# A change to a kernel

A Trainium2 kernel in raw Bass. Each change is traced through the code before it is run; then its result is given, and at the end why.

## The inputs

From the reference program:

~~~python
kernel_name = 'mk_conv_preact_d4_conv_nchw16_r4_77368a'
~~~

The reference program's inputs, by name, type and shape:

~~~text
x: float32 [8, 16, 128, 128]
L0_conv_w_experts: float32 [3, 16, 16, 3, 3]
L0_conv_bias: float32 [16]
L0_conv_fc_w: float32 [3, 16]
L0_conv_fc_b: float32 [3]
L1_conv_weight: float32 [16, 1, 3, 3]
L3_conv_w1: float32 [64, 128]
L3_conv_w2: float32 [64, 64]
L3_conv_w3: float32 [64, 64]
L3_conv_w4: float32 [64, 64]
L3_conv_w5: float32 [64, 64]
~~~

## The kernel

This version passes the check below. Parts that the changes do not touch are left out, as marked.

~~~python
from contextlib import ExitStack
import numpy as np
import concourse.bass as bass
from concourse import mybir
F32 = mybir.dt.float32
ALU = mybir.AluOpType
ACT = mybir.ActivationFunctionType
AX = mybir.AxisListType
B, C, H, W = 8, 16, 128, 128
R = 8
K = H // R
P = R * C
N = K * W
Q = 4
KB = K // Q
CH = KB * W
EXPERTS = 3
HID = 64
M = P // 32
BOX = 17
RAD = BOX // 2
PITCH = W + BOX
EPS = 1e-5
HALO = 6 * C
LAYERS = 4
CONSTS = {}
def _constants():
    r, c = np.divmod(np.arange(P), C)
    dr = r[None, :] - r[:, None]
    same = c[None, :] == c[:, None]
    hk = np.arange(P) % (2 * C)
    below, hc = np.divmod(hk, C)
    edge = np.where(below, R - 1, 0)[:, None]
    early = [("group", (c[None, :] // 2 == c[:, None] // 2) / (2 * R)),
             ("neg_group", (c[None, :] // 2 == c[:, None] // 2) / (-2.0 * R)),
             ("chan", same / R),
             ("neg_half", np.full((P, 1), -0.5)),
             ("tap_mask", np.stack([np.arange(R)[None, :] == r[:, None] - kh + 1 for kh in range(3)], 1)),
             ("halo_mask", edge == np.arange(R)[None, :])]
    channel = [("ones", np.ones((C, P))), ("spread", np.arange(C)[:, None] == c[None, :])]
    for n in range(6):
        h = np.arange(HALO)[None, :]
        channel.append((f"spread_halo{n}", (h // C == n) & (h % C == np.arange(C)[:, None])))
    late = [("ident", np.eye(P)), ("one", np.ones((P, 1)))]
    for kh in range(3):
        late.append((f"tap{kh}", same & (dr == 1 - kh)))
    late.append(("halo_tap", (hc[:, None] == c[None, :]) & (edge == r[None, :])))
    late += [("box_above", same & (dr <= 0)), ("box_own", same), ("box_below", same & (dr >= 0))]
    late += [("near_own", same & (abs(dr) <= 1)),
             ("near_above", (same & (dr == 1 - R))[:, 0:32]),
             ("near_below", (same & (dr == R - 1))[:, P - 32:P])]
    o = np.arange(P) % HID
    late.append(("fold", (o // 32 * 8 + o % 8)[:, None] == np.arange(C)[None, :]))
    tables = []
    for n, parts in enumerate((early, channel, late)):
        at, cols = 0, []
        for name, m in parts:
# ... lines 58 to 60 left out
            cols.append(m)
            at += m.shape[1]
        tables.append(np.concatenate(cols, axis=1))
    return tables
def build(nc, x, w_experts, conv_bias, fc_w, fc_b, w_depth, w1, w2, w3, w4, w5, con_early, con_channel, con_late, out):
    with ExitStack() as ctx:
        def sb(name, shape):
            return ctx.enter_context(nc.sbuf_tensor(name, shape, F32))
        def pb(name, shape):
            return ctx.enter_context(nc.psum_tensor(name, shape, F32))
        def sem(name):
            return ctx.enter_context(nc.semaphore(name))
        tables = [sb(f"con{n}", list(a.shape)) for n, a in enumerate((con_early, con_channel, con_late))]
        def const(name, rows=None):
            table, at, n = CONSTS[name]
            return tables[table][0:rows or tables[table].shape[0], at:at + n]
        xs = sb("xs", [P, B * N])
        y0 = sb("y0", [P, K, W + 2])
        y1 = sb("y1", [P, K, W + 2])
        y2 = sb("y2", [P, K * PITCH + BOX])
        y3 = sb("y3", [P, K, W + 2])
        halo0 = sb("halo0", [HALO, K, W])
        halo1 = sb("halo1", [HALO, K, W])
        rowbox = sb("rowbox", [P, K + 2, PITCH])
        pairsum = sb("pairsum", [P, K, W])
        rownear = sb("rownear", [P, K + 2, W])
        near = sb("near", [P, N])
        u = sb("u", [P, M, CH])
        g = sb("g", [P, M, CH])
        wc_in = sb("wc_in", [C, EXPERTS * C, 9])
        wd_in = sb("wd_in", [C, 9])
        bias_in = sb("bias_in", [C, 1])
        fcb_in = sb("fcb_in", [1, EXPERTS])
        wc = sb("wc", [P, EXPERTS, C, 9])
        wh = sb("wh", [HALO, EXPERTS, C])
        wmix = sb("wmix", [P, 2, C * 9])
# ... lines 97 to 103 left out
        th1 = sb("th1", [HALO, P])
        bias0 = sb("bias0", [P, 1])
        fcT = sb("fcT", [C, EXPERTS])
        fcb = sb("fcb", [P, EXPERTS])
        w1raw = sb("w1raw", [P, P])
        w1eff = sb("w1eff", [P, C])
        wnat = sb("wnat", [P, M + 3, P])
        wT = sb("wT", [P, M + 3, P])
        w5raw = sb("w5raw", [HID, 2, HID])
        w5T = sb("w5T", [P, 32])
        s_row = sb("s_row", [P, 4])
        k_row = sb("k_row", [P, 3])
        n_row = sb("n_row", [P, 4])
# ... lines 117 to 131 left out
        s_early = sem("s_early")
        s_channel = sem("s_channel")
        s_late = sem("s_late")
        s_weights = sem("s_weights")
        x_loaded = sem("x_loaded")
        zeroed = sem("zeroed")
# ... lines 138 to 142 left out
        norm_step = [sem(f"norm_step{k}") for k in range(4)]
        y0_written = sem("y0_written")
        y1_written = sem("y1_written")
        y2_written = sem("y2_written")
        y3_written = sem("y3_written")
        box_rows = sem("box_rows")
        near_rows = sem("near_rows")
        halo0_in = sem("halo0_in")
        halo1_in = sem("halo1_in")
        conv_mm = [sem(f"conv_mm{k}") for k in range(4)]
        conv_evac = [sem(f"conv_evac{k}") for k in range(4)]
        route_step = sem("route_step")
        logits_mm = sem("logits_mm")
        route_exp = sem("route_exp")
# ... lines 157 to 159 left out
        z_mm = sem("z_mm")
        relu_done = sem("relu_done")
# ... lines 162 to 168 left out
        ov = out.rearrange("b c (k r) w -> b r c k w", r=R)
        def sample(i, j=None):
            if j is None:
                return xs[:, bass.ds(i * N, N)]
            return xs[:, bass.ds(i * N + j * CH, CH)]
        def blocks(t, j):
            return t[:, j * KB:(j + 1) * KB, :]
        STAT = Q + 5
        NORM = 2
        ROUTE = 6
        MIX = 6
        SPREAD = 6
        HALO0 = 12 * 16
        HALO1 = 6 * 16
        LOAD = 16
        def zn(j, q, l, m):
            return j * (Q * LAYERS * M) + (q * LAYERS + l) * M + m + 1
        CLIP = ()
        CLIP_LAST = (0, 2)
        def clips(j):
            return CLIP_LAST if isinstance(j, int) and j == B - 1 else CLIP
        def clip_n(j, q, l, m):
            c = clips(j)
            return j * (Q * LAYERS * len(CLIP)) + (q * LAYERS + l) * len(c) + c.index(m) + 1
        def relu_n(j, q, l, m):
            c = [a for a in range(M) if a not in clips(j)]
            return j * (Q * LAYERS * (M - len(CLIP))) + (q * LAYERS + l) * len(c) + c.index(m) + 1
        LAYER = (0, 2, 1, 3)
        AHEAD = (1, 0, 1, 0)
        def part_before(t, p):
            if p:
                return t - 1, p - 1
            return None if isinstance(t, int) and t == 1 else (t - 2, Q - 1)
        NEXT = {0: 1, 1: 2, 2: 3}
        def work(t, p, early, late):
            k, i = LAYER[p], t + AHEAD[p]
            return (k, i) if (early if AHEAD[p] else late) else None
        def before(t, p, early, late):
            if p == 0:
                return None if isinstance(t, int) and t < 0 else (1, 0) if isinstance(t, int) and t == 0 else (3, t - 1)
            for q in range(p - 1, -1, -1):
                if work(t, q, early, late):
                    return work(t, q, early, late)
            return (3, t - 1)
        def rounds(eng, one):
            one(-1, True, False, False, True)
            one(0, True, True, False, True)
            one(1, True, True, True, True)
            with eng.Fori(2, B - 2) as t:
                one(t, True, True, True, True)
            one(B - 2, True, True, True, False)
            one(B - 1, False, True, True, False)
            one(B, False, False, True, False)
        def spread(eng, i):
            eng.wait_ge(mix_step, i * MIX + MIX)
            mixed = wmix[:, 0, :].rearrange("p (o a b) -> p a b o", a=3, b=3)
            mask = const("tap_mask").rearrange("p (a r) -> p a r", a=3)
            for kh in range(3):
                for kw in range(3):
                    ins = eng.tensor_tensor(
                        tpart[:, kh, kw, :].rearrange("p (r o) -> p r o", o=C),
                        mixed[:, kh, kw, :].unsqueeze(1).to_broadcast([P, R, C]),
                        mask[:, kh, :].unsqueeze(2).to_broadcast([P, R, C]), ALU.mult)
                ins.then_inc(spread_step, 1)
            eng.tensor_tensor(th0[:, :].rearrange("p (r o) -> p r o", o=C),
                               whmix[:, 0, :].unsqueeze(1).to_broadcast([HALO, R, C]),
                               const("halo_mask", HALO).unsqueeze(2).to_broadcast([HALO, R, C]), ALU.mult).then_inc(spread_step, 1)
            eng.wait_ge(spread_step, i * SPREAD + 3)
            eng.tensor_tensor(t0[:, :, :], tpart[:, 0, :, :], tpart[:, 1, :, :], ALU.add).then_inc(spread_step, 1)
            eng.wait_ge(spread_step, i * SPREAD + 5)
            eng.tensor_tensor(t0[:, :, :], t0[:, :, :], tpart[:, 2, :, :], ALU.add).then_inc(spread_step, 1)
        block = ctx.enter_context(nc.Block())
        @block.sync
        def _(sp):
            def load(i):
                sp.dma_start(xs[:, bass.ds(i * N, N)].rearrange("p (k w) -> p k w", w=W), xv[i]).then_inc(x_loaded, 16)
            load(0)
            sp.dma_start(tables[0][:, :], con_early).then_inc(s_early, 16)
            def halos0(i):
                sp.wait_ge(y0_written, 3 * i + 3)
                for kw in range(3):
                    a, b = kw * 2 * C, (kw * 2 + 1) * C
                    for dst, rows in ((halo0[a:a + C, 1:K], y0[(R - 1) * C:P, 0:K - 1, kw:kw + W]),
                                      (halo0[a:a + C, 0:1], y0[C:2 * C, 0:1, kw:kw + W]),
                                      (halo0[b:b + C, 0:K - 1], y0[0:C, 1:K, kw:kw + W]),
                                      (halo0[b:b + C, K - 1:K], y0[(R - 2) * C:(R - 1) * C, K - 1:K, kw:kw + W])):
                        sp.dma_start(dst, rows).then_inc(halo0_in, 16)
            def halos1(i):
                sp.wait_ge(y1_written, i + 1)
                for kw in range(3):
                    a, b = kw * 2 * C, (kw * 2 + 1) * C
                    for dst, rows in ((halo1[a:a + C, 1:K], y1[(R - 1) * C:P, 0:K - 1, kw:kw + W]),
                                      (halo1[b:b + C, 0:K - 1], y1[0:C, 1:K, kw:kw + W])):
                        sp.dma_start(dst, rows).then_inc(halo1_in, 16)
            def store(j):
                sp.wait_ge(out_evac, Q * j + Q)
                sp.dma_start(ov[j] if isinstance(j, int) else ov[bass.ds(j, 1)].rearrange("b r c k w -> (b r) c k w"),
                             xs[:, bass.ds(j * N, N)].rearrange("p (k w) -> p k w", w=W)).then_inc(out_stored, 16)
            def one(t, early, late, mlp, more):
                if early:
                    halos1(t + 1)
                if more:
                    halos0(t + 2)
                if isinstance(t, int) and t < 1:
                    for i in range(2 + 3 * (t + 1), 5 + 3 * (t + 1)):
                        sp.wait_ge(x_loaded, LOAD * i)
                        load(i)
                if mlp:
                    store(t - 1)
            sp.dma_start(tables[2][:, :], con_late).then_inc(s_late, 16)
            halos0(0)
            sp.wait_ge(zeroed, 3)
            sp.wait_ge(x_loaded, LOAD)
            load(1)
            rounds(sp, one)
            sp.wait_ge(out_stored, B * LOAD)
        @block.gpsimd
        def _(pool):
            pool.memset(wnat[:, :, :], 0.0).then_inc(zeroed, 1)
            pool.memset(w5T[:, :], 0.0).then_inc(zeroed, 1)
            pool.memset(halo1[:, :, :], 0.0).then_inc(zeroed, 1)
            for t in (y1, y3):
                pool.memset(t[:, :, 0:1], 0.0).then_inc(zeroed, 1)
                pool.memset(t[:, :, W + 1:W + 2], 0.0).then_inc(zeroed, 1)
            pool.memset(y2[:, :], 0.0).then_inc(zeroed, 1)
            for t in (rowbox, rownear):
                pool.memset(t[:, 0, :], 0.0).then_inc(zeroed, 1)
                pool.memset(t[:, K + 1, :], 0.0).then_inc(zeroed, 1)
            pool.wait_ge(zeroed, 12)
            pool.wait_ge(s_early, 16)
            def scales(i, k):
                pool.wait_ge(stat_step[k], i * STAT + STAT)
                pool.tensor_tensor(st[k][:, 0:1], nv[k][:, 1:2], const("neg_half"), ALU.pow).then_inc(norm_step[k], 1)
                pool.wait_ge(norm_step[k], i * NORM + 1)
                pool.tensor_tensor(st[k][:, 1:2], gs[k][:, 2:3], st[k][:, 0:1], ALU.mult).then_inc(norm_step[k], 1)
            def one(t, early, late, mlp, more):
                if more:
                    scales(t + 2, 0)
                if early:
                    scales(t + 1, 1)
                if late:
                    scales(t, 3)
                if more:
                    spread(pool, t + 2)
                if early:
                    scales(t + 1, 2)
            scales(0, 0)
            rounds(pool, one)
        @block.scalar
        def _(act):
            act.dma_start(tables[1][:, :], con_channel).then_inc(s_channel, 16)
            with nc.allow_non_contiguous_dma(reason="small weights, once"):
                act.dma_start(wc_in[:, :, :], w_experts.rearrange("n o c a b -> c (n o) (a b)")).then_inc(s_channel, 16)
                act.dma_start(wd_in[:, :], w_depth.rearrange("c z a b -> c (z a b)")).then_inc(s_channel, 16)
                act.dma_start(bias_in[:, :], conv_bias.rearrange("(c z) -> c z", z=1)).then_inc(s_channel, 16)
                act.dma_start(fcT[:, :], fc_w.rearrange("n c -> c n")).then_inc(s_channel, 16)
            act.dma_start(fcb_in[:, :], fc_b.rearrange("(z n) -> z n", z=1)).then_inc(s_channel, 16)
            for p in range(2):
                act.dma_start(w1raw[p * HID:(p + 1) * HID, :], w1).then_inc(s_weights, 16)
                act.dma_start(w5raw[:, p, :], w5).then_inc(s_weights, 16)
            act.wait_ge(zeroed, 1)
            for p in range(2):
                for l, w in enumerate((w2, w3, w4)):
                    act.dma_start(wnat[p * HID:(p + 1) * HID, M + l, p * HID:(p + 1) * HID], w).then_inc(s_weights, 16)
            def normal0(i):
                act.wait_ge(norm_step[0], i * NORM + NORM)
                act.activation(y0[:, :, 1:W + 1], sample(i).rearrange("p (k w) -> p k w", w=W), ACT.Identity,
                               bias=st[0][:, 1:2], scale=st[0][:, 0:1]).then_inc(y0_written, 1)
                act.wait_ge(y0_written, 3 * i + 1)
                act.copy(y0[:, :, 0:1], y0[:, :, 2:3]).then_inc(y0_written, 1)
                act.copy(y0[:, :, W + 1:W + 2], y0[:, :, W - 1:W]).then_inc(y0_written, 1)
            def normal1(i):
                act.wait_ge(norm_step[1], i * NORM + NORM)
                act.activation(y1[:, :, 1:W + 1], sample(i).rearrange("p (k w) -> p k w", w=W), ACT.Abs,
                               bias=st[1][:, 1:2], scale=st[1][:, 0:1]).then_inc(y1_written, 1)
            def softmax_exp(i):
                act.wait_ge(route_step, i * ROUTE + 4)
                act.activation(ex[:, 0:EXPERTS], logit[:, :], ACT.Exp, bias=nmax[:, 0:1],
                               accum_out=ex[:, EXPERTS:EXPERTS + 1]).then_inc(route_exp, 1)
            def elu(j, q, l):
                def relu(m):
                    act.wait_ge(z_mm, zn(j, q, l, m))
                    act.activation(u[:, m, :], pz[:, m, :], ACT.Relu, scale=-1.0,
                                   bias=s_row[:, l - 1:l] if l else 0.0).then_inc(relu_done, 1)
                def exp(m):
                    if m in clips(j):
                        act.wait_ge(clip_done, clip_n(j, q, l, m))
                        act.activation(u[:, m, :], u[:, m, :], ACT.Exp).then_inc(exp_done, 1)
                    else:
                        act.wait_ge(relu_done, relu_n(j, q, l, m))
                        act.activation(u[:, m, :], u[:, m, :], ACT.Exp, scale=-1.0).then_inc(exp_done, 1)
                if clips(j):
                    relu(1)
                    exp(0)
                    exp(1)
                    exp(2)
                    relu(3)
                    exp(3)
                else:
                    relu(0)
                    for m in range(1, M):
                        relu(m)
                        exp(m - 1)
                    exp(M - 1)
            def one(t, early, late, mlp, more):
                for p in range(4):
                    for l in range(LAYERS):
                        if mlp:
                            elu(t - 1, p, l)
                        if p == 1 and l == 1 and early:
                            normal1(t + 1)
                        if p == 1 and l == 2 and more:
                            softmax_exp(t + 2)
                        if p == 2 and l == 0 and more:
                            normal0(t + 2)
            normal0(0)
            softmax_exp(0)
            rounds(act, one)
        @block.tensor
        def _(pe):
            def group_sums(i, k):
                pe.wait_ge(stat_step[k], i * STAT + Q + 2)
                pe.matmul(psm[:, 0:2], const("group"), ms[k][:, :], start=True, stop=True)
                last = pe.matmul(psm[:, 2:3], const("neg_group"), ms[k][:, 0:1], start=True, stop=True)
                if k == 0:
                    last = pe.matmul(psm[:, 3:4], const("chan"), ms[k][:, 0:1], start=True, stop=True)
                last.then_inc(sums_mm[k], 1)
            def logits(i):
                pe.wait_ge(route_step, i * ROUTE + 2)
                pe.matmul(psm[:, 8:8 + EXPERTS], const("ones", C), fcp[:, :], start=True, stop=True).then_inc(logits_mm, 1)
            def conv_chunk(i, k, j, last_conv):
                o = pc[:, j % 2, :]
                if j >= 2:
                    pe.wait_ge(conv_evac[k], Q * i + j - 1)
                elif last_conv:
                    pe.wait_ge(conv_evac[last_conv[0]], Q * last_conv[1] + j + 3)
                if k == 0:
                    if j == 0:
                        pe.wait_ge(y0_written, 3 * i + 3)
                        pe.wait_ge(spread_step, SPREAD * i + SPREAD)
                    for kw in range(3):
                        pe.matmul(o, t0[:, kw, :], blocks(y0, j)[:, :, kw:kw + W], start=kw == 0, stop=False)
                    if j == 0:
                        pe.wait_ge(halo0_in, HALO0 * i + HALO0)
                    last = pe.matmul(o, th0[:, :], blocks(halo0, j), start=False, stop=True)
                elif k == 1:
                    if j == 0:
                        if isinstance(i, int) and i == 0:
                            pe.wait_ge(setup_dve, SETUP_DVE)
                        pe.wait_ge(y1_written, i + 1)
                    for kw in range(3):
                        pe.matmul(o, t1[:, kw, :], blocks(y1, j)[:, :, kw:kw + W], start=kw == 0, stop=False)
                    if j == 0:
                        pe.wait_ge(halo1_in, HALO1 * i + HALO1)
                    last = pe.matmul(o, th1[:, :], blocks(halo1, j), start=False, stop=True)
                elif k == 2:
                    pe.wait_ge(box_rows, Q * i + min(j + 2, Q))
                    for d, name in enumerate(("box_above", "box_own", "box_below")):
                        last = pe.matmul(o, const(name), rowbox[:, j * KB + d:(j + 1) * KB + d, RAD:RAD + W],
                                         start=d == 0, stop=d == 2)
                else:
                    if j == 0:
                        pe.wait_ge(near_rows, 2 * i + 2)
                    pe.matmul(o, const("near_own"), rownear[:, j * KB + 1:(j + 1) * KB + 1, :], start=True, stop=True)
                    pe.matmul(o[0:32], const("near_above"), rownear[:, j * KB:(j + 1) * KB, :], start=False, stop=True,
                              skip_group_check=True)
                    last = pe.matmul(o[P - 32:P], const("near_below"), rownear[:, j * KB + 2:(j + 1) * KB + 2, :],
                                     start=False, stop=True, skip_group_check=True)
                last.then_inc(conv_mm[k], 1)
            def layer(j, q, l):
                for m in range(M):
                    if l == 0:
                        if q > 0:
                            pe.wait_ge(g_written, zn(j, q - 1, LAYERS - 1, m))
                        elif not (isinstance(j, int) and j == 0):
                            pe.wait_ge(g_written, zn(j - 1, Q - 1, LAYERS - 1, m))
                        if m == 0:
                            pe.wait_ge(conv_evac[3], Q * j + q + 1)
                        pe.matmul(pz[:, m, :], wT[:, m, :], near[:, q * CH:(q + 1) * CH],
                                  start=True, stop=True).then_inc(z_mm, 1)
                    else:
                        pe.wait_ge(g_written, zn(j, q, l - 1, m))
                        pe.matmul(pz[:, m, :], wT[:, M + l - 1, :], g[:, m, :],
                                  start=True, stop=True).then_inc(z_mm, 1)
            def last_layer(j, q):
                pe.wait_ge(g_written, zn(j, q, LAYERS - 1, M - 1))
                for m in range(M):
                    last = pe.matmul(po[32 * m:32 * m + 32, :], w5T[:, :], g[:, m, :],
                                     start=True, stop=True)
                last.then_inc(out_mm, 1)
            def one(t, early, late, mlp, more):
                for p in range(4):
                    conv = work(t, p, early, late)
                    prev = work(t, p - 1, early, late) if p else None
                    for l in range(LAYERS):
                        if mlp:
                            layer(t - 1, p, l)
                            if l == 0 and part_before(t, p):
                                last_layer(*part_before(t, p))
                        if l == 0 and prev and prev[0] != 3:
                            group_sums(prev[1], NEXT[prev[0]])
                        if p == 0 and l == 2 and more:
                            group_sums(t + 2, 0)
                        if p == 1 and l == 1 and more:
                            logits(t + 2)
                        if conv:
                            conv_chunk(conv[1], conv[0], l, before(t, p, early, late))
            def spread_channels():
                pe.wait_ge(s_channel, 16 * N_CHANNEL_DMA)
                pe.matmul(pc[:, 0, 0:EXPERTS * C * 9], const("spread", C), wc_in[:, :, :].rearrange("c n t -> c (n t)"),
                          start=True, stop=True)
# ... lines 480 to 485 left out
                for n, tap in enumerate(taps):
                    last = pe.matmul(pc[0:HALO, 1, 100:101], const(f"spread_halo{n}", C), wd_in[:, tap:tap + 1], start=n == 0, stop=n == 5)
                last.then_inc(setup_pe, 1)
            pe.wait_ge(s_early, 16)
            group_sums(0, 0)
            spread_channels()
            pe.wait_ge(s_late, 16)
            pe.wait_ge(setup_dve, 2)
            for n in range(M + 3):
                last = pe.transpose(pz[:, :, :].rearrange("p a n -> p (a n)")[:, n * P:(n + 1) * P], wnat[:, n, :], const("ident"))
            last.then_inc(setup_pe, 1)
            pe.matmul(po[:, 16:16 + C], w5raw[:, :, :].rearrange("k p c -> k (p c)"), const("fold", HID),
                      start=True, stop=True).then_inc(setup_pe, 1)
            logits(0)
            pe.wait_ge(setup_dve, 6)
            for l in range(3):
                pe.matmul(po[:, 64 + l:65 + l], wT[:, M + l, :], const("one"), start=True, stop=True)
            for m in range(M):
                last = pe.matmul(po[32 * m:32 * m + 32, 67:68], w5T[:, :], const("one"), start=True, stop=True)
            last.then_inc(setup_pe, 1)
            rounds(pe, one)
            last_layer(B - 1, Q - 1)
        @block.vector
        def _(dve):
            def setup_natural():
                dve.wait_ge(s_weights, 16 * N_WEIGHT_DMA)
                dve.wait_ge(zeroed, 2)
                dve.tensor_reduce(w1eff[:, :], w1raw[:, :].rearrange("p (c e) -> p c e", e=8), AX.X, ALU.add).then_inc(setup_dve, 1)
                dve.wait_ge(setup_dve, 1)
# ... lines 515 to 519 left out
            def setup_channels():
                dve.wait_ge(setup_pe, 1)
                dve.tensor_copy(wc[:, :, :, :].rearrange("p n o t -> p (n o t)"), pc[:, 0, 0:EXPERTS * C * 9])
                dve.tensor_copy(wd[:, :], pc[:, 0, 500:509])
                dve.tensor_copy(bias0[:, :], pc[:, 0, 510:511])
                dve.tensor_copy(fcb[:, :], pc[:, 0, 440:440 + EXPERTS])
                dve.tensor_copy(wh[:, :, :].rearrange("p n o -> p (n o)"), pc[0:HALO, 1, 0:EXPERTS * C])
                dve.tensor_copy(wdh[:, :], pc[0:HALO, 1, 100:101]).then_inc(setup_dve, 1)
# ... lines 528 to 535 left out
            def setup_depthwise():
                dve.wait_ge(setup_pe, 4)
                dve.tensor_copy(s_row[:, :], po[:, 64:68]).then_inc(setup_dve, 1)
                dve.wait_ge(setup_dve, 7)
                dve.tensor_scalar(k_row[:, 0:3], s_row[:, 0:3], -1.0, 1.0, ALU.mult, ALU.add).then_inc(setup_dve, 1)
                dve.tensor_scalar(n_row[:, :], s_row[:, :], -1.0, None, ALU.mult).then_inc(setup_dve, 1)
                dve.wait_ge(s_late, 16)
                for kh in range(3):
                    for kw in range(3):
                        if kh:
                            dve.wait_ge(setup_dve, 7 + 3 * kh + kw)
                            dve.scalar_tensor_tensor(out=t1[:, kw, :], in0=const(f"tap{kh}"), scalar=wd[:, 3 * kh + kw:3 * kh + kw + 1],
                                                     in1=t1[:, kw, :], op0=ALU.mult, op1=ALU.add).then_inc(setup_dve, 1)
                        else:
                            dve.tensor_scalar(t1[:, kw, :], const("tap0"), wd[:, kw:kw + 1], None, ALU.mult).then_inc(setup_dve, 1)
                dve.tensor_scalar(th1[:, :], const("halo_tap", HALO), wdh[:, 0:1], None, ALU.mult).then_inc(setup_dve, 1)
# ... lines 552 to 559 left out
            def merge_stats(i, k):
                dve.wait_ge(stat_step[k], i * STAT + Q)
                dve.nop(nofuse=True)
                dve.bn_aggr(ms[k][:, :], bn[k][:, :, :].rearrange("p q s -> p (q s)")).then_inc(stat_step[k], 1)
                dve.wait_ge(stat_step[k], i * STAT + Q + 1)
                dve.scalar_tensor_tensor(out=ms[k][:, 1:2], in0=ms[k][:, 0:1], scalar=ms[k][:, 0:1], in1=ms[k][:, 1:2],
                                         op0=ALU.mult, op1=ALU.add).then_inc(stat_step[k], 1)
            def group_var(i, k):
# ... lines 568 to 571 left out
                dve.scalar_tensor_tensor(out=nv[k][:, 0:1], in0=gs[k][:, 0:1], scalar=gs[k][:, 0:1], in1=gs[k][:, 1:2],
                                         op0=ALU.mult, op1=ALU.subtract).then_inc(stat_step[k], 1)
                dve.wait_ge(stat_step[k], i * STAT + Q + 4)
                dve.tensor_scalar(nv[k][:, 1:2], nv[k][:, 0:1], -1.0, EPS, ALU.mult, ALU.add).then_inc(stat_step[k], 1)
            def pool_features(i):
                dve.wait_ge(norm_step[0], i * NORM + NORM)
                dve.tensor_scalar(pooled[:, :], gs[0][0:C, 3:4], st[0][0:C, 0:1], st[0][0:C, 1:2], ALU.mult, ALU.add).then_inc(route_step, 1)
                dve.wait_ge(route_step, i * ROUTE + 1)
                dve.tensor_scalar(fcp[:, :], fcT[:, :], pooled[:, 0:1], None, ALU.mult).then_inc(route_step, 1)
            def softmax_in(i):
                dve.wait_ge(logits_mm, i + 1)
                dve.tensor_tensor(logit[:, :], psm[:, 8:8 + EXPERTS], fcb[:, :], ALU.add).then_inc(route_step, 1)
                dve.wait_ge(route_step, i * ROUTE + 3)
                dve.tensor_reduce(nmax[:, :], logit[:, :], AX.X, ALU.max, negate=True).then_inc(route_step, 1)
            def mix(i):
                n = MIX * i
                dve.wait_ge(route_exp, i + 1)
                dve.reciprocal(nmax[:, :], ex[:, EXPERTS:EXPERTS + 1]).then_inc(route_step, 1)
                dve.wait_ge(route_step, i * ROUTE + 5)
                dve.tensor_scalar(route[:, :], ex[:, 0:EXPERTS], nmax[:, 0:1], None, ALU.mult).then_inc(route_step, 1)
                dve.wait_ge(route_step, i * ROUTE + 6)
                src = [wc[:, e, :, :].rearrange("p o t -> p (o t)") for e in range(EXPERTS)]
                srch = [wh[:, e, :] for e in range(EXPERTS)]
                dve.tensor_scalar(wmix[:, 0, :], src[0], route[:, 0:1], None, ALU.mult).then_inc(mix_step, 1)
                dve.tensor_scalar(whmix[:, 0, :], srch[0], route[0:HALO, 0:1], None, ALU.mult).then_inc(mix_step, 1)
                for e in range(1, EXPERTS):
                    dve.wait_ge(mix_step, n + 2 * e)
                    dve.scalar_tensor_tensor(out=wmix[:, e % 2, :], in0=src[e], scalar=route[:, e:e + 1],
                                             in1=wmix[:, (e + 1) % 2, :], op0=ALU.mult, op1=ALU.add).then_inc(mix_step, 1)
                    dve.scalar_tensor_tensor(out=whmix[:, e % 2, :], in0=srch[e], scalar=route[0:HALO, e:e + 1],
                                             in1=whmix[:, (e + 1) % 2, :], op0=ALU.mult, op1=ALU.add).then_inc(mix_step, 1)
            def evacuate(i, k, c):
                dve.wait_ge(conv_mm[k], Q * i + c + 1)
                o = pc[:, c % 2, :]
                if k == 0:
# ... lines 607 to 617 left out
            def elu(j, q, l):
                def clip(m):
                    dve.wait_ge(z_mm, zn(j, q, l, m))
                    dve.tensor_scalar(u[:, m, :], pz[:, m, :], n_row[:, l - 1:l] if l else 0.0, 0.0,
                                      ALU.add, ALU.min).then_inc(clip_done, 1)
                def join(m):
                    dve.wait_ge(exp_done, zn(j, q, l, m))
                    dve.scalar_tensor_tensor(out=g[:, m, :], in0=pz[:, m, :], scalar=k_row[:, l - 1:l] if l else 1.0,
                                             in1=u[:, m, :], op0=ALU.add, op1=ALU.max).then_inc(g_written, 1)
                if clips(j):
                    clip(0)
                join(0)
                if clips(j):
                    clip(2)
                for m in range(1, M):
                    join(m)
            def output(j, q):
                dve.wait_ge(out_mm, Q * j + q + 1)
                dve.scalar_tensor_tensor(out=sample(j, q), in0=po[:, :], scalar=n_row[:, 3:4], in1=sample(j, q),
                                         op0=ALU.add, op1=ALU.add).then_inc(out_evac, 1)
            def normal2(i):
                dve.wait_ge(norm_step[2], i * NORM + NORM)
                rows = y2[:, BOX:BOX + K * PITCH].rearrange("p (k w) -> p k w", w=PITCH)[:, :, 0:W]
                dve.tensor_scalar(rows, sample(i).rearrange("p (k w) -> p k w", w=W), st[2][:, 0:1], st[2][:, 1:2],
                                  ALU.mult, ALU.add).then_inc(y2_written, 1)
            def box_scan(i, c):
                if c == 0:
                    dve.wait_ge(y2_written, i + 1)
                rb = rowbox[:, 1:K + 1, :].rearrange("p k w -> p (k w)")
                n = KB * PITCH
                dve.tensor_tensor_scan(rb[:, c * n:(c + 1) * n], y2[:, c * n + BOX:(c + 1) * n + BOX],
                                       y2[:, c * n:(c + 1) * n], 0.0, ALU.add, ALU.subtract).then_inc(box_rows, 1)
            def normal3(i):
                dve.wait_ge(norm_step[3], i * NORM + NORM)
                dve.tensor_scalar(y3[:, :, 1:W + 1], sample(i).rearrange("p (k w) -> p k w", w=W), st[3][:, 0:1],
                                  st[3][:, 1:2], ALU.mult, ALU.add).then_inc(y3_written, 1)
            def near_pairs(i):
                dve.wait_ge(y3_written, i + 1)
                dve.tensor_tensor(pairsum[:, :, :], y3[:, :, 0:W], y3[:, :, 1:W + 1], ALU.add).then_inc(near_rows, 1)
            def near_triples(i):
                dve.wait_ge(near_rows, 2 * i + 1)
                dve.tensor_tensor(rownear[:, 1:K + 1, :], pairsum[:, :, :], y3[:, :, 2:W + 2], ALU.add).then_inc(near_rows, 1)
            def one(t, early, late, mlp, more):
                for p in range(4):
                    conv = work(t, p, early, late)
                    prev = work(t, p - 1, early, late) if p else None
                    for l in range(LAYERS):
                        if mlp:
                            if l == 0 and part_before(t, p):
                                output(*part_before(t, p))
                            elu(t - 1, p, l)
                        if l == 0 and prev and prev[0] != 3:
                            group_var(prev[1], NEXT[prev[0]])
                        if more:
                            if p == 0 and l < 2:
                                chunk_stats(t + 2, 0, 2 * l)
                                chunk_stats(t + 2, 0, 2 * l + 1)
                                if l == 1:
                                    merge_stats(t + 2, 0)
                            if p == 0 and l == 3:
                                group_var(t + 2, 0)
                            if p == 1 and l == 0:
                                pool_features(t + 2)
                            if p == 1 and l == 2:
                                softmax_in(t + 2)
                            if p == 2 and l == 0:
                                mix(t + 2)
                        if p == 2 and late:
                            if l == 1:
                                normal3(t)
                            if l == 2:
                                near_pairs(t)
                            if l == 3:
                                near_triples(t)
                        if p == 3 and early:
                            if l == 1:
                                normal2(t + 1)
                            if l >= 2:
                                box_scan(t + 1, 2 * l - 4)
                                box_scan(t + 1, 2 * l - 3)
                        if conv:
                            k, i = conv
                            evacuate(i, k, l)
                            if k < 3:
                                chunk_stats(i, k + 1, l)
                    if conv and conv[0] < 3:
                        merge_stats(conv[1], conv[0] + 1)
# ... lines 705 to 710 left out
            pool_features(0)
            setup_transposed()
            softmax_in(0)
            mix(0)
            spread(dve, 0)
            setup_depthwise()
            rounds(dve, one)
            output(B - 1, Q - 1)
SETUP_DVE = 9 + 9 + 1
N_CHANNEL_DMA = 6
N_WEIGHT_DMA = 4 + 6
_INS = ["x", "L0_conv_w_experts", "L0_conv_bias", "L0_conv_fc_w", "L0_conv_fc_b", "L1_conv_weight",
        "L3_conv_w1", "L3_conv_w2", "L3_conv_w3", "L3_conv_w4", "L3_conv_w5"]
def kernel(**inputs):
# ... lines 725 to 730 left out
    for name, a in given.items():
        arrays[f"in_{name}_dram"] = a
        args.append(nc.dram_tensor(f"in_{name}_dram", a.shape, mybir.dt.from_np(a.dtype), kind="ExternalInput").ap())
    args.append(nc.dram_tensor("out_0_dram", (B, C, H, W), F32, kind="ExternalOutput").ap())
# ... lines 735 to 738 left out
~~~

## The check

Each version is built for the chip and then run in the instruction-level simulator with its race detector on. The run must end, and the outputs must be finite and agree with the reference within bounds. A version can fail by a data race, a semaphore race, a deadlock, NaN or inf, wrong values, a read of memory that it has not written, or a refusal by the build. The simulator fills memory that was never written with NaN and refuses most reads of bytes that still belong to an earlier tile.

## Change 1, to the kernel above

~~~diff
--- before.py
+++ after.py
@@ -3,6 +3,7 @@
 import concourse.bass as bass
 from concourse import mybir
 F32 = mybir.dt.float32
+F32R = mybir.dt.float32r
 ALU = mybir.AluOpType
 ACT = mybir.ActivationFunctionType
 AX = mybir.AxisListType
@@ -46,9 +47,8 @@
         late.append((f"tap{kh}", same & (dr == 1 - kh)))
     late.append(("halo_tap", (hc[:, None] == c[None, :]) & (edge == r[None, :])))
     late += [("box_above", same & (dr <= 0)), ("box_own", same), ("box_below", same & (dr >= 0))]
-    late += [("near_own", same & (abs(dr) <= 1)),
-             ("near_above", (same & (dr == 1 - R))[:, 0:32]),
-             ("near_below", (same & (dr == R - 1))[:, P - 32:P])]
+    late += [("near_above", same & (dr == 1 - R)), ("near_own", same & (abs(dr) <= 1)),
+             ("near_below", same & (dr == R - 1))]
     o = np.arange(P) % HID
     late.append(("fold", (o // 32 * 8 + o % 8)[:, None] == np.arange(C)[None, :]))
     tables = []
@@ -64,13 +64,12 @@
     return tables
 def build(nc, x, w_experts, conv_bias, fc_w, fc_b, w_depth, w1, w2, w3, w4, w5, con_early, con_channel, con_late, out):
     with ExitStack() as ctx:
-        def sb(name, shape):
-            return ctx.enter_context(nc.sbuf_tensor(name, shape, F32))
+        def sb(name, shape, dtype=F32):
+            return ctx.enter_context(nc.sbuf_tensor(name, shape, dtype))
         def pb(name, shape):
             return ctx.enter_context(nc.psum_tensor(name, shape, F32))
         def sem(name):
             return ctx.enter_context(nc.semaphore(name))
-        tables = [sb(f"con{n}", list(a.shape)) for n, a in enumerate((con_early, con_channel, con_late))]
         def const(name, rows=None):
             table, at, n = CONSTS[name]
             return tables[table][0:rows or tables[table].shape[0], at:at + n]
@@ -81,12 +80,21 @@
         y3 = sb("y3", [P, K, W + 2])
         halo0 = sb("halo0", [HALO, K, W])
         halo1 = sb("halo1", [HALO, K, W])
-        rowbox = sb("rowbox", [P, K + 2, PITCH])
-        pairsum = sb("pairsum", [P, K, W])
-        rownear = sb("rownear", [P, K + 2, W])
+        box_sum = sb("box_sum", [P, 2, KB * PITCH])
+        box_part = [sb(f"box_part{n}", [P, K + 2, W], F32R) for n in range(2)]
+        near_sum = sb("near_sum", [P, 2, KB, W])
+        near_part = [sb(f"near_part{n}", [P, K + 2, W], F32R) for n in range(2)]
+        box_mat = sb("box_mat", [P, 3, P], F32R)
+        near_mat = sb("near_mat", [P, 3, P], F32R)
         near = sb("near", [P, N])
         u = sb("u", [P, M, CH])
         g = sb("g", [P, M, CH])
+        u_flat = u[:, :, :].rearrange("p m n -> p (m n)")
+        g_flat = g[:, :, :].rearrange("p m n -> p (m n)")
+        con0 = sb("con0", list(con_early.shape))
+        NAT = (M + 3) * P
+        tables = [con0[:, :], u_flat[0:C, NAT:NAT + con_channel.shape[1]], g_flat[:, 0:con_late.shape[1]]]
+        wnat = u_flat[:, 0:NAT].rearrange("p (m n) -> p m n", n=P)
         wc_in = sb("wc_in", [C, EXPERTS * C, 9])
         wd_in = sb("wd_in", [C, 9])
         bias_in = sb("bias_in", [C, 1])
@@ -107,7 +115,6 @@
         fcb = sb("fcb", [P, EXPERTS])
         w1raw = sb("w1raw", [P, P])
         w1eff = sb("w1eff", [P, C])
-        wnat = sb("wnat", [P, M + 3, P])
         wT = sb("wT", [P, M + 3, P])
         w5raw = sb("w5raw", [HID, 2, HID])
         w5T = sb("w5T", [P, 32])
@@ -146,7 +153,13 @@
         y2_written = sem("y2_written")
         y3_written = sem("y3_written")
         box_rows = sem("box_rows")
+        box_high = sem("box_high")
+        box_low = sem("box_low")
+        near_pairs_done = sem("near_pairs_done")
         near_rows = sem("near_rows")
+        near_high = sem("near_high")
+        near_low = sem("near_low")
+        matrices = sem("matrices")
         halo0_in = sem("halo0_in")
         halo1_in = sem("halo1_in")
         conv_mm = [sem(f"conv_mm{k}") for k in range(4)]
@@ -173,6 +186,10 @@
             return xs[:, bass.ds(i * N + j * CH, CH)]
         def blocks(t, j):
             return t[:, j * KB:(j + 1) * KB, :]
+        def own_rows(t, c):
+            return t[:, 1 + c * KB:1 + (c + 1) * KB, :]
+        def box_chunk(c):
+            return box_sum[:, c % 2, :].rearrange("p (k w) -> p k w", w=PITCH)[:, :, RAD:RAD + W]
         STAT = Q + 5
         NORM = 2
         ROUTE = 6
@@ -243,7 +260,7 @@
             def load(i):
                 sp.dma_start(xs[:, bass.ds(i * N, N)].rearrange("p (k w) -> p k w", w=W), xv[i]).then_inc(x_loaded, 16)
             load(0)
-            sp.dma_start(tables[0][:, :], con_early).then_inc(s_early, 16)
+            sp.dma_start(tables[0], con_early).then_inc(s_early, 16)
             def halos0(i):
                 sp.wait_ge(y0_written, 3 * i + 3)
                 for kw in range(3):
@@ -275,7 +292,7 @@
                         load(i)
                 if mlp:
                     store(t - 1)
-            sp.dma_start(tables[2][:, :], con_late).then_inc(s_late, 16)
+            sp.dma_start(tables[2], con_late).then_inc(s_late, 16)
             halos0(0)
             sp.wait_ge(zeroed, 3)
             sp.wait_ge(x_loaded, LOAD)
@@ -291,32 +308,45 @@
                 pool.memset(t[:, :, 0:1], 0.0).then_inc(zeroed, 1)
                 pool.memset(t[:, :, W + 1:W + 2], 0.0).then_inc(zeroed, 1)
             pool.memset(y2[:, :], 0.0).then_inc(zeroed, 1)
-            for t in (rowbox, rownear):
-                pool.memset(t[:, 0, :], 0.0).then_inc(zeroed, 1)
-                pool.memset(t[:, K + 1, :], 0.0).then_inc(zeroed, 1)
-            pool.wait_ge(zeroed, 12)
+            for t in (*box_part, *near_part):
+                pool.memset(t[:, 0, :].bitcast(F32), 0.0).then_inc(zeroed, 1)
+                pool.memset(t[:, K + 1, :].bitcast(F32), 0.0).then_inc(zeroed, 1)
+            pool.wait_ge(zeroed, 16)
             pool.wait_ge(s_early, 16)
             def scales(i, k):
                 pool.wait_ge(stat_step[k], i * STAT + STAT)
                 pool.tensor_tensor(st[k][:, 0:1], nv[k][:, 1:2], const("neg_half"), ALU.pow).then_inc(norm_step[k], 1)
                 pool.wait_ge(norm_step[k], i * NORM + 1)
                 pool.tensor_tensor(st[k][:, 1:2], gs[k][:, 2:3], st[k][:, 0:1], ALU.mult).then_inc(norm_step[k], 1)
+            def lower_box(i, c):
+                pool.wait_ge(box_high, Q * i + c + 1)
+                pool.tensor_tensor(own_rows(box_part[1], c), box_chunk(c), own_rows(box_part[0], c), ALU.subtract).then_inc(box_low, 1)
+            def lower_near(i, c):
+                pool.wait_ge(near_high, Q * i + c + 1)
+                pool.tensor_tensor(own_rows(near_part[1], c), near_sum[:, c % 2], own_rows(near_part[0], c), ALU.subtract).then_inc(near_low, 1)
             def one(t, early, late, mlp, more):
+                if late:
+                    lower_box(t, 2)
+                    lower_box(t, 3)
                 if more:
                     scales(t + 2, 0)
                 if early:
                     scales(t + 1, 1)
                 if late:
                     scales(t, 3)
+                    for c in range(Q):
+                        lower_near(t, c)
                 if more:
                     spread(pool, t + 2)
                 if early:
                     scales(t + 1, 2)
+                    lower_box(t + 1, 0)
+                    lower_box(t + 1, 1)
             scales(0, 0)
             rounds(pool, one)
         @block.scalar
         def _(act):
-            act.dma_start(tables[1][:, :], con_channel).then_inc(s_channel, 16)
+            act.dma_start(tables[1], con_channel).then_inc(s_channel, 16)
             with nc.allow_non_contiguous_dma(reason="small weights, once"):
                 act.dma_start(wc_in[:, :, :], w_experts.rearrange("n o c a b -> c (n o) (a b)")).then_inc(s_channel, 16)
                 act.dma_start(wd_in[:, :], w_depth.rearrange("c z a b -> c (z a b)")).then_inc(s_channel, 16)
@@ -341,6 +371,16 @@
                 act.wait_ge(norm_step[1], i * NORM + NORM)
                 act.activation(y1[:, :, 1:W + 1], sample(i).rearrange("p (k w) -> p k w", w=W), ACT.Abs,
                                bias=st[1][:, 1:2], scale=st[1][:, 0:1]).then_inc(y1_written, 1)
+            def round_box(i, c):
+                act.wait_ge(box_rows, Q * i + c + 1)
+                if c == 0 and not (isinstance(i, int) and i == 0):
+                    act.wait_ge(conv_mm[2], Q * i)
+                act.copy(own_rows(box_part[0], c), box_chunk(c)).then_inc(box_high, 1)
+            def round_near(i, c):
+                act.wait_ge(near_rows, Q * i + c + 1)
+                if c == 0 and not (isinstance(i, int) and i == 0):
+                    act.wait_ge(conv_mm[3], Q * i)
+                act.copy(own_rows(near_part[0], c), near_sum[:, c % 2]).then_inc(near_high, 1)
             def softmax_exp(i):
                 act.wait_ge(route_step, i * ROUTE + 4)
                 act.activation(ex[:, 0:EXPERTS], logit[:, :], ACT.Exp, bias=nmax[:, 0:1],
@@ -375,12 +415,24 @@
                     for l in range(LAYERS):
                         if mlp:
                             elu(t - 1, p, l)
+                        if p == 0 and l == 0 and late:
+                            round_box(t, 2)
+                            round_box(t, 3)
                         if p == 1 and l == 1 and early:
                             normal1(t + 1)
                         if p == 1 and l == 2 and more:
                             softmax_exp(t + 2)
                         if p == 2 and l == 0 and more:
                             normal0(t + 2)
+                        if p == 2 and l == 3 and late:
+                            round_near(t, 0)
+                            round_near(t, 1)
+                        if p == 3 and l == 0 and late:
+                            round_near(t, 2)
+                            round_near(t, 3)
+                        if p == 3 and l == 3 and early:
+                            round_box(t + 1, 0)
+                            round_box(t + 1, 1)
             normal0(0)
             softmax_exp(0)
             rounds(act, one)
@@ -396,6 +448,12 @@
             def logits(i):
                 pe.wait_ge(route_step, i * ROUTE + 2)
                 pe.matmul(psm[:, 8:8 + EXPERTS], const("ones", C), fcp[:, :], start=True, stop=True).then_inc(logits_mm, 1)
+            def banded(o, mats, parts, j):
+                for d in range(3):
+                    for n in range(2):
+                        last = pe.matmul(o, mats[:, d, :], parts[n][:, j * KB + d:(j + 1) * KB + d, :],
+                                         start=d == 0 and n == 0, stop=d == 2 and n == 1)
+                return last
             def conv_chunk(i, k, j, last_conv):
                 o = pc[:, j % 2, :]
                 if j >= 2:
@@ -422,18 +480,15 @@
                         pe.wait_ge(halo1_in, HALO1 * i + HALO1)
                     last = pe.matmul(o, th1[:, :], blocks(halo1, j), start=False, stop=True)
                 elif k == 2:
-                    pe.wait_ge(box_rows, Q * i + min(j + 2, Q))
-                    for d, name in enumerate(("box_above", "box_own", "box_below")):
-                        last = pe.matmul(o, const(name), rowbox[:, j * KB + d:(j + 1) * KB + d, RAD:RAD + W],
-                                         start=d == 0, stop=d == 2)
+                    pe.wait_ge(box_low, Q * i + min(j + 2, Q))
+                    if isinstance(i, int) and i == 0 and j == 0:
+                        pe.wait_ge(matrices, 1)
+                    last = banded(o, box_mat, box_part, j)
                 else:
-                    if j == 0:
-                        pe.wait_ge(near_rows, 2 * i + 2)
-                    pe.matmul(o, const("near_own"), rownear[:, j * KB + 1:(j + 1) * KB + 1, :], start=True, stop=True)
-                    pe.matmul(o[0:32], const("near_above"), rownear[:, j * KB:(j + 1) * KB, :], start=False, stop=True,
-                              skip_group_check=True)
-                    last = pe.matmul(o[P - 32:P], const("near_below"), rownear[:, j * KB + 2:(j + 1) * KB + 2, :],
-                                     start=False, stop=True, skip_group_check=True)
+                    pe.wait_ge(near_low, Q * i + min(j + 2, Q))
+                    if isinstance(i, int) and i == 0 and j == 0:
+                        pe.wait_ge(matrices, 2)
+                    last = banded(o, near_mat, near_part, j)
                 last.then_inc(conv_mm[k], 1)
             def layer(j, q, l):
                 for m in range(M):
@@ -643,20 +698,24 @@
             def box_scan(i, c):
                 if c == 0:
                     dve.wait_ge(y2_written, i + 1)
-                rb = rowbox[:, 1:K + 1, :].rearrange("p k w -> p (k w)")
+                if c >= 2:
+                    dve.wait_ge(box_low, Q * i + c - 1)
                 n = KB * PITCH
-                dve.tensor_tensor_scan(rb[:, c * n:(c + 1) * n], y2[:, c * n + BOX:(c + 1) * n + BOX],
+                dve.tensor_tensor_scan(box_sum[:, c % 2, :], y2[:, c * n + BOX:(c + 1) * n + BOX],
                                        y2[:, c * n:(c + 1) * n], 0.0, ALU.add, ALU.subtract).then_inc(box_rows, 1)
             def normal3(i):
                 dve.wait_ge(norm_step[3], i * NORM + NORM)
                 dve.tensor_scalar(y3[:, :, 1:W + 1], sample(i).rearrange("p (k w) -> p k w", w=W), st[3][:, 0:1],
                                   st[3][:, 1:2], ALU.mult, ALU.add).then_inc(y3_written, 1)
-            def near_pairs(i):
-                dve.wait_ge(y3_written, i + 1)
-                dve.tensor_tensor(pairsum[:, :, :], y3[:, :, 0:W], y3[:, :, 1:W + 1], ALU.add).then_inc(near_rows, 1)
-            def near_triples(i):
-                dve.wait_ge(near_rows, 2 * i + 1)
-                dve.tensor_tensor(rownear[:, 1:K + 1, :], pairsum[:, :, :], y3[:, :, 2:W + 2], ALU.add).then_inc(near_rows, 1)
+            def near_sums(i, c):
+                if c == 0:
+                    dve.wait_ge(y3_written, i + 1)
+                if c >= 2:
+                    dve.wait_ge(near_low, Q * i + c - 1)
+                y = blocks(y3, c)
+                dve.tensor_tensor(near_sum[:, c % 2], y[:, :, 0:W], y[:, :, 1:W + 1], ALU.add).then_inc(near_pairs_done, 1)
+                dve.wait_ge(near_pairs_done, Q * i + c + 1)
+                dve.tensor_tensor(near_sum[:, c % 2], near_sum[:, c % 2], y[:, :, 2:W + 2], ALU.add).then_inc(near_rows, 1)
             def one(t, early, late, mlp, more):
                 for p in range(4):
                     conv = work(t, p, early, late)
@@ -685,10 +744,9 @@
                         if p == 2 and late:
                             if l == 1:
                                 normal3(t)
-                            if l == 2:
-                                near_pairs(t)
-                            if l == 3:
-                                near_triples(t)
+                            if l >= 2:
+                                near_sums(t, 2 * l - 4)
+                                near_sums(t, 2 * l - 3)
                         if p == 3 and early:
                             if l == 1:
                                 normal2(t + 1)
@@ -714,6 +772,12 @@
             mix(0)
             spread(dve, 0)
             setup_depthwise()
+            for d, side in enumerate(("above", "own", "below")):
+                last = dve.tensor_copy(box_mat[:, d, :], const(f"box_{side}"))
+            last.then_inc(matrices, 1)
+            for d, side in enumerate(("above", "own", "below")):
+                last = dve.tensor_copy(near_mat[:, d, :], const(f"near_{side}"))
+            last.then_inc(matrices, 1)
             rounds(dve, one)
             output(B - 1, Q - 1)
 SETUP_DVE = 9 + 9 + 1
~~~

### Trace

1. The diff in order.
   - `F32R` is added. `near_above` and `near_below` become full P-wide matrices in the late table.
   - `sb` takes a dtype. The three table tensors go: con0 stays its own tensor, `tables[1]` becomes a slice of `u`, `tables[2]` a slice of `g`, and `wnat` a slice of `u`.
   - `rowbox`, `pairsum` and `rownear` go. `box_sum`, `box_part`, `near_sum`, `near_part`, `box_mat` and `near_mat` arrive.
   - Semaphores `box_high`, `box_low`, `near_pairs_done`, `near_high`, `near_low` and `matrices` arrive, with helpers `own_rows` and `box_chunk`.
   - Pool: eight edge memsets, `zeroed` target 16, `lower_box`, `lower_near`.
   - ACT: `round_box`, `round_near`. PE: `banded`, with new waits for k=2 and k=3.
   - DVE: scans into `box_sum`, `near_sums` in four chunks, six matrix copies.

2. Sizes of the aliases. CH = 4*128 = 512 and M = 4, so `u` and `g` have 2048 columns. NAT = 7*128 = 896. The channel table is 128 + 128 + 6*96 = 832 wide, ending at 1728. The late table is 128+1+384+128+384+384+16 = 1425 wide. Both fit, and `wnat` (0..895) is disjoint from the channel table (896..1727), so the Pool memset and the `con_channel` DMA do not overlap.

3. Space. Growth: new tensors 4640+18432+4096+18432+3072 = 48672 bytes; removed rowbox 10440, pairsum 8192, rownear 9216, wnat 3584, con1 3328 and old con2 4932 = 39692. The net is +8980 bytes. The visible large tensors, with tpart, t0, t1 and th0 inferred from their views, come to about 209500 bytes against about 212,800 usable (the Trainium skill's SBUF page gives about 208 KiB). Some small declarations are left out, so the exact total cannot be formed. The printed lines show no overflow.

4. `zeroed`: wnat, w5T and halo1 give 3; y1 and y3 edges give 4; y2 gives 1; four parts times two edge rows give 8. The sum is 16, as waited.

5. Box handshake. Is `box_sum` slot 0 reused early? Scan c=2 waits `box_low >= Q*i + 1`, so chunk 0 has been read by ACT (`box_high`) and Pool. For scan c=0 of the next sample, DVE has already passed `conv_mm[2]` of the previous sample in `evacuate`, and PE waited `box_low` Q*i+4 there. `box_part[0]` is rewritten after `act.wait_ge(conv_mm[2], Q * i)`, and Pool's write to `box_part[1]` follows through `box_high`. PE chunk j reads rows up to (j+1)*4+1, one row of chunk j+1, matched by `min(j + 2, Q)`. Ordered.

6. Near handshake. DVE issues chunks 0,1 at p=2,l=2 and chunks 2,3 at l=3. Chunk 2 waits `near_low` Q*i+1. That needs ACT's `round_near(t, 0)` at p=2,l=3 after `elu(t-1, 2, 3)`; DVE's own `elu` for that layer stands before `near_sums` in its stream. The pair sum and triple sum are separated by `near_pairs_done`. No cycle.

7. Box cycle question. DVE scan 2 at p=3,l=3 waits for ACT `round_box(t+1, 0)` at the same point, after `elu(t-1,3,3)`. DVE's joins for that layer precede the scan. Pool reaches `lower_box(t+1,0)` after `scales(t+1,2)`, whose statistics come from p=3,l=0, and after `lower_near(t,3)`, fed by ACT at p=3,l=0. Chunks 2,3 are rounded at p=0,l=0 of the next round, and PE needs them at p=1. No deadlock.

8. Matrices. `box_mat` and `near_mat` are written by DVE after `s_late`, and PE waits `matrices` 1 and 2 at sample 0. Part edge rows are zeroed on Pool before its first `box_low`. The operands of `banded` are all F32R; 512 fp32 columns fill one bank, within the PSUM rule. The Trainium skill does not say how the builder treats a mixed F32/F32R subtraction on Pool, so this gives no finding.

9. Who still reads the late table in `g` when the MLP starts? Its printed users are `ident`, `fold` and `one` on PE during setup, taps and copies on DVE during setup. DVE waited `setup_pe` 4 before `setup_depthwise`, and the first join writes `g` in round t=1. No late constant is read in a round now, because `banded` uses the matrices. That alias ends in time.

10. Who still reads the channel table in `u`? `spread` and `spread_halo` are setup only. `ones` is first in `channel`, so it lies at `u_flat[0:16, 896:1024]`, inside `u[:, 1, :]` (columns 512..1023). Its printed reader is `logits`: `pe.matmul(psm[:, 8:8 + EXPERTS], const("ones", C), fcp[:, :], ...)`. That is called in `rounds` too: `if p == 1 and l == 1 and more: logits(t + 2)`. The diff does not change it.

11. Run the rounds. t=-1 calls logits(1) and t=0 calls logits(2); both have mlp False, so ACT has not written `u` and the ones survive. At t=1, mlp and more are True. By p=1,l=1, ACT has run elu for sample 0, p=0 and has written `u[:, 1, :]` with relu and exp results. Nothing reloads the ones, so logits(3) multiplies by ELU intermediates.

12. Is that read even ordered against the writes? PE issues `layer(0, 1, 1)`, four matmuls, then logits(3). ACT's `relu(1)` for the same layer waits only `z_mm >= zn(0,1,1,1)`, which the second of those matmuls gives, and writes `u[:, 1, :]`; `exp(1)` writes it again. PE's logits waits `route_step >= 3*6 + 2`, from `pool_features(3)` at DVE p=1,l=0, before the joins of l=1. No wait on `relu_done` or `exp_done` stands before the matmul, and ACT waits on no `logits_mm` before the relu. Thus PE's read and ACT's writes of partitions 0..15, columns 896..1023 are unordered. The same pair recurs for every t from 1 to B-3.

13. `wnat` in `u[:, 0:2, :]` is read by the setup transposes only. ACT's first relu waits on a `z_mm` from a PE matmul issued after them, so this sibling alias closes.

14. Weighing. Handshakes and setup lifetimes close. The unretired `ones` constant does not: it is overwritten before logits(3), and the access is also unordered against ACT. The values would be wrong as well, but the race detector should meet the PE read against the ACT write during the run, before any comparison of outputs. The forecast is a data race on `u`.

Verdict before the run: it fails with a data race (chance of passing: 4 in 100).

### Result

The version failed with a data race.

~~~text
RaceCondition: Single-core race (core 0)
READ(u) without proper synchronization with prior op WRITE(u) which is Activation instruction #84, but this READ is only synchronized with Activation instructions through #82.
Prior Instruction I-661 : ACT Activation wait:S[z_mm]>=22 out=[dt.float32@u_set+512:[[2048, 128], [1, 512]]] in=[dt.float32@pz_set+512:[[2048, 128], [1, 512]], dt.float32@s_row_set:[[4, 128], [1, 1]], -1, 0] func=ActivationFunctionType.Relu  update:S[relu_done]++1
Current Instruction I-2380 :  PE Matmult wait:S[route_step]>=20 out=[dt.float32@psm_set+8:[[512, 128], [1, 3]]] in=[dt.float32@fcp_set:[[3, 16], [1, 3]], dt.float32@u_set+896:[[2048, 16], [1, 128]]] start_tensor_calc=True stop_tensor_calc=True tile_size=(32, 128) tile_position=(0, 0)  update:S[logits_mm]++1
~~~

## Trying a fix

Step 12 found it, on step 10's alias: I-661, `z_mm` >= 22, is `relu(1)` writing `u` from 512; I-2380, `route_step` >= 20, is `logits(3)` reading `ones` at 896 over 16 partitions. `ones` needs storage that lasts; con0 has it.

~~~diff
--- before.py
+++ after.py
@@ -38,6 +38,7 @@
              ("neg_half", np.full((P, 1), -0.5)),
              ("tap_mask", np.stack([np.arange(R)[None, :] == r[:, None] - kh + 1 for kh in range(3)], 1)),
-             ("halo_mask", edge == np.arange(R)[None, :])]
-    channel = [("ones", np.ones((C, P))), ("spread", np.arange(C)[:, None] == c[None, :])]
+             ("halo_mask", edge == np.arange(R)[None, :]),
+             ("ones", np.ones((P, P)))]
+    channel = [("spread", np.arange(C)[:, None] == c[None, :])]
     for n in range(6):
         h = np.arange(HALO)[None, :]
~~~

`const("ones", C)` now reads con0, which is loaded once and never rewritten; PE waits `s_early` before its first `logits`. The channel table keeps only setup constants. con0 grows by 128 columns, 512 bytes a partition, against roughly 3300 bytes left before the unprinted small tensors, so space is likely enough. The main doubt is a second race in later rounds, or the rounded arithmetic, which the first stop hid. Chance of passing: 88 in 100.

The patched version passed the check.

The run confirms that the patched version builds, fits in memory, ends without a race and agrees with the reference; it was not run on a chip. The patch cures the fault and adds no wait: `logits` now reads `con0`, which no printed line writes after its load. It gives up 512 bytes a partition and none of the change. The forecast's roughly 3300 bytes left rested on a total that infers left-out declarations. The printed code shows no other place to mend.

## Why change 1 failed

The deciding rule is that a constant must not be overwritten before its last reader has finished, unless it is reloaded in order before the next read. It follows from the code. Before the change each table was its own `sb` tensor, so no ELU write could reach the constant and `logits` needed no wait on ACT.

A chip would be harmed. ACT's p=0 writes to `u[:, 1, :]` have already destroyed the ones before `logits(3)`, and nothing reloads them. The Trainium skill's architecture page also says that engines synchronise only through semaphores. No version was run on a chip, so the values it would give are not known.

The trace in hindsight. The forecast before the first run was right, and steps 10 to 12 decided it. Their thresholds recount to the message's. The changes in space of step 3 recount from the printed shapes: 48672 added, 39692 removed, net 8980. Step 3's total of about 209500 rested on left-out declarations; the patched version, 512 bytes a partition larger, still builds. Step 8 left open the mixed F32/F32R subtraction on Pool. The patched version keeps that subtraction and passes, so this check accepts it, which settles nothing about the chip. The wrong values named in steps 11 and 14 were not reached by the failing run; the patch removes their cause.

To carry over. When a setup table is moved into a scratch buffer that the main loop writes, list every constant in it with its last reader. A constant still read in the loop needs storage that the loop does not write before that read, or an ordered reload.
